# A change to a kernel

A Trainium2 kernel in Tile for eight cores. Each change is traced through the code before it is run; then its result is given, and at the end why.

## The reference

~~~python
import numpy as np
import jax
import jax.numpy as jnp
def _softmax(x, axis=-1):
    return jax.nn.softmax(x, axis=axis)
def _gelu(x):
    return jax.nn.gelu(x, approximate=True)
def _silu(x):
    return jax.nn.silu(x)
def _sigmoid(x):
    return jax.nn.sigmoid(x)
def _layernorm(x, axis=-1, eps=1e-05):
    m = jnp.mean(x, axis=axis, keepdims=True)
    v = jnp.var(x, axis=axis, keepdims=True)
    return (x - m) / jnp.sqrt(v + eps)
def _scatter_add(tgt, idx, src, axis=0):
    return tgt.at[idx].add(src)
def _segment_sum(src, seg, n):
    return jax.ops.segment_sum(src, seg, n)
kernel_name = 'mk_seq_postln_d1_jaxref_r4_0ffbc5'
def setup_float32(seed: int=0):
    np.random.seed(seed)
    _w = jnp.asarray
    def _L0_attn_setup():
        import math
        import jax, jax.numpy as jnp
        import numpy as np
        NUM_HEAD = 16
        EMB = 512
        HEAD_DIM = EMB // NUM_HEAD
        B, T = (2, 512)
        def get_slopes(n):
            start = 2 ** (-2 ** (-(math.log2(n) - 3)))
            return np.array([start * start ** i for i in range(n)], dtype=np.float32)
        key = jax.random.key(0)
        ks = jax.random.split(key, 5)
        x = jax.random.normal(ks[0], (B, T, EMB), jnp.float32)
        def w(k, scale=0.02):
            return jax.random.normal(k, (EMB, EMB), jnp.float32) * scale
        return {'x': x, 'Wq': w(ks[1]), 'bq': jnp.zeros((EMB,), jnp.float32), 'Wk': w(ks[2]), 'bk': jnp.zeros((EMB,), jnp.float32), 'Wv': w(ks[3]), 'bv': jnp.zeros((EMB,), jnp.float32), 'Wo': w(ks[4], scale=0.02 / math.sqrt(24)), 'bo': jnp.zeros((EMB,), jnp.float32)}
    _L0_attn_in = _L0_attn_setup()
    def _L0_ffn_setup():
        import jax, jax.numpy as jnp
        import numpy as np
        D_MODEL = 512
        D_FF = 2048
        N_EXPERTS = 4
        B, S = (2, 512)
        key = jax.random.key(0)
        ks = jax.random.split(key, 6)
        scale = 0.02
        return {'hidden_states': jax.random.normal(ks[0], (B, S, D_MODEL), dtype=jnp.float32), 'Wr': jax.random.normal(ks[1], (D_MODEL, N_EXPERTS), dtype=jnp.float32) * scale, 'br': jnp.zeros((N_EXPERTS,), dtype=jnp.float32), 'Wg': jax.random.normal(ks[2], (N_EXPERTS, D_MODEL, D_FF), dtype=jnp.float32) * scale, 'Wu': jax.random.normal(ks[3], (N_EXPERTS, D_MODEL, D_FF), dtype=jnp.float32) * scale, 'Wd': jax.random.normal(ks[4], (N_EXPERTS, D_FF, D_MODEL), dtype=jnp.float32) * scale}
    _L0_ffn_in = _L0_ffn_setup()
    _d = {'L0_attn_x': _L0_attn_in['x'], 'L0_attn_Wq': _L0_attn_in['Wq'], 'L0_attn_bq': _L0_attn_in['bq'], 'L0_attn_Wk': _L0_attn_in['Wk'], 'L0_attn_bk': _L0_attn_in['bk'], 'L0_attn_Wv': _L0_attn_in['Wv'], 'L0_attn_bv': _L0_attn_in['bv'], 'L0_attn_Wo': _L0_attn_in['Wo'], 'L0_attn_bo': _L0_attn_in['bo'], 'L0_ffn_Wr': _L0_ffn_in['Wr'], 'L0_ffn_br': _L0_ffn_in['br'], 'L0_ffn_Wg': _L0_ffn_in['Wg'], 'L0_ffn_Wu': _L0_ffn_in['Wu'], 'L0_ffn_Wd': _L0_ffn_in['Wd']}
    _x0 = _d['L0_attn_x']
    _d['L0_attn_x'] = jax.random.normal(jax.random.fold_in(jax.random.key(0), 1), (4, 512, 512), dtype=_x0.dtype)
    del _x0
    return _d
def reference_float32(L0_attn_x, L0_attn_Wq, L0_attn_bq, L0_attn_Wk, L0_attn_bk, L0_attn_Wv, L0_attn_bv, L0_attn_Wo, L0_attn_bo, L0_ffn_Wr, L0_ffn_br, L0_ffn_Wg, L0_ffn_Wu, L0_ffn_Wd):
    def _L0_attn_ref(x, Wq, bq, Wk, bk, Wv, bv, Wo, bo):
        import math
        import jax, jax.numpy as jnp
        import numpy as np
        NUM_HEAD = 16
        EMB = 512
        HEAD_DIM = EMB // NUM_HEAD
        B, T = (2, 512)
        def get_slopes(n):
            start = 2 ** (-2 ** (-(math.log2(n) - 3)))
            return np.array([start * start ** i for i in range(n)], dtype=np.float32)
        Bx, Tx, C = x.shape
        slopes = jnp.asarray(get_slopes(NUM_HEAD))
        def split_heads(y):
            return y.reshape(Bx, Tx, NUM_HEAD, HEAD_DIM).transpose(0, 2, 1, 3)
        q = split_heads(x @ Wq + bq)
        k = split_heads(x @ Wk + bk)
        v = split_heads(x @ Wv + bv)
        attn = jnp.einsum('bhqd,bhkd->bhqk', q, k) / jnp.sqrt(jnp.float32(HEAD_DIM))
        alibi = -slopes[:, None, None] * (Tx - 1 - jnp.arange(Tx, dtype=jnp.float32))[None, None, :]
        attn = attn + alibi
        causal = jnp.tril(jnp.ones((Tx, Tx), dtype=bool))[None, None]
        attn = jnp.where(causal, attn, jnp.finfo(jnp.float32).min)
        p = jax.nn.softmax(attn, axis=-1)
        out = jnp.einsum('bhqk,bhkd->bhqd', p, v).transpose(0, 2, 1, 3).reshape(Bx, Tx, C)
        return out @ Wo + bo
    def _L0_ffn_ref(hidden_states, Wr, br, Wg, Wu, Wd):
        import jax, jax.numpy as jnp
        import numpy as np
        D_MODEL = 512
        D_FF = 2048
        N_EXPERTS = 4
        B, S = (2, 512)
        b, s, d = hidden_states.shape
        x = hidden_states.reshape(-1, d)
        logits = x @ Wr + br
        probs = jax.nn.softmax(logits, axis=-1)
        top_w, top_idx = jax.lax.top_k(probs, 1)
        g = jnp.einsum('td,edf->tef', x, Wg)
        u = jnp.einsum('td,edf->tef', x, Wu)
        h = jax.nn.silu(g) * u
        y = jnp.einsum('tef,efd->ted', h, Wd)
        sel = jnp.take_along_axis(y, top_idx[:, :, None], axis=1)[:, 0]
        out = sel * top_w
        return out.reshape(b, s, d)
    x = L0_attn_x
    x = _layernorm(x + _L0_attn_ref(x, L0_attn_Wq, L0_attn_bq, L0_attn_Wk, L0_attn_bk, L0_attn_Wv, L0_attn_bv, L0_attn_Wo, L0_attn_bo), axis=-1)
    x = _layernorm(x + _L0_ffn_ref(x, L0_ffn_Wr, L0_ffn_br, L0_ffn_Wg, L0_ffn_Wu, L0_ffn_Wd), axis=-1)
    return x
_drawn_inputs = setup_float32
def setup_float32(seed=0):
    import zlib
    import numpy as np
    out = dict(_drawn_inputs(seed))
    spreads = {'L0_attn_bq': (0.0, 0.8),
     'L0_attn_bk': (0.0, 0.8),
     'L0_attn_bv': (0.0, 0.8),
     'L0_attn_bo': (0.0, 0.1),
     'L0_ffn_br': (0.0, 0.394)}
    factors = {'L0_attn_Wq': 8.0, 'L0_attn_Wk': 8.0, 'L0_attn_Wv': 4.601, 'L0_attn_Wo': 3.733}
    for name, (base, spread) in spreads.items():
        noise = np.random.default_rng([zlib.crc32(name.encode()), seed]).standard_normal(out[name].shape)
        drawn = base * np.exp(spread * noise) if base else spread * noise
        out[name] = jnp.asarray(drawn.astype(out[name].dtype))
    for name, factor in factors.items():
        out[name] = (out[name] * factor).astype(out[name].dtype)
    return out
def setup_inputs():
    return {k: jnp.asarray(v).astype(jnp.bfloat16) for k, v in setup_float32(0).items()}
def reference(**inputs):
    out = reference_float32(**{k: v.astype(jnp.float32) for k, v in inputs.items()})
    return jax.tree.map(lambda v: v.astype(jnp.bfloat16), out)
~~~

## The kernel

This version passes the check below.

~~~python
import math
import numpy as np
import ml_dtypes
import concourse.bass as bass
from concourse import mybir
from concourse.libnrt import (
    PhysicalAddress,
    get_dma_mask_from_physical,
    logical_to_physical_core_id,
)
from concourse.kernels.custom_comms.operand import DstId, remote_transfer
BF = mybir.dt.bfloat16
F32 = mybir.dt.float32
I32 = mybir.dt.int32
I16 = mybir.dt.int16
ALU = mybir.AluOpType
ACTF = mybir.ActivationFunctionType
AX = mybir.AxisListType
NEG = -1e30
FILL = (0, 0, 0, 0)
SLOPES = np.array([2.0 ** (-0.5 * (h + 1)) for h in range(16)], dtype=np.float32)
def input_shard_spec():
    return {
        "L0_attn_x": (("core_a", "core_b"), None, None),
        "L0_ffn_Wg": (None, None, "hbm"),
        "L0_ffn_Wu": (None, None, "hbm"),
        "L0_ffn_Wd": (None, "hbm", None),
    }
def _tile_of(c, t):
    return c if t == 0 else 3 - c
def _consts():
    base = np.zeros((2, 128, 768), np.float32)
    kaug = np.zeros((2, 128, 512), np.float32)
    p = np.arange(128)
    cm = np.zeros((2, 128, 256), np.float32)
    for c in range(2):
        order = [c, 1 - c, 3 - c, 2 + c]
        kpos = np.concatenate([t * 128 + p for t in order])
        for t, off, nk in ((0, 0, 256), (1, 256, 512)):
            q = _tile_of(c, t) * 128 + p
            k = kpos[:nk] if t == 0 else kpos.reshape(4, 128)[[0, 2, 1, 3]].reshape(-1)
            base[c, :, off : off + nk] = np.where(
                k[None, :] <= q[:, None], (k[None, :] - 256).astype(np.float32), NEG
            )
        ma = np.zeros(512)
        mb = np.zeros(512)
        if c == 0:
            ma[128:256] = NEG
        else:
            mb[384:512] = NEG
        for j in range(4):
            for r, v in enumerate((kpos - 256.0, np.ones(512), ma, mb)):
                kaug[c, 32 * j + r] = v
    tri = (p[:, None] < p[None, :]).astype(np.float32)
    e0 = np.zeros((128, 128))
    e0[0] = 1.0
    e01 = np.zeros((128, 128))
    e01[0:2] = 1.0
    offr = np.zeros((128, 8))
    offr[0] = np.tile([0.0, -512.0, 512.0, -1024.0], 2)
    offr[1] = np.tile([0.0, 1.0, 0.0, 1.0], 2)
    cst = np.concatenate([tri, np.ones((128, 128)), NEG * (p[:, None] > p[None, :]), e0, e01, offr], axis=1)
    fc = np.zeros((128, 64), np.float32)
    fc[:, 0:8] = np.tile([4.0, 3.0, 2.0, 1.0], 2)
    fc[:, 16:24] = np.tile([1.0, -1.0, 1.0, -1.0], 2)
    fc[:, 48] = -0.5
    for g in range(4):
        fc[:, 49 + g] = 1.0 / (math.sqrt(32.0) * SLOPES[4 * g + p // 32])
    fc[:, 24:32] = 128.0 * np.arange(8)[None, :] + p[:, None]
    iota = np.tile(np.arange(1024, dtype=np.int16)[None, :], (128, 1))
    b = ml_dtypes.bfloat16
    return base.astype(b), kaug.astype(b), cst.astype(b), fc, iota
def _phys(arm, r):
    return logical_to_physical_core_id(arm.logical - arm.logical % 8 + r, arm.node_id_4, trn_type="TRN2")
def _send(tcc, arm, jobs):
    transfers = []
    for r, mask, sem, src, dst in jobs:
        ph = _phys(arm, r)
        pa = PhysicalAddress.from_phys(ph)
        m = get_dma_mask_from_physical(arm.pa.phys, ph) & mask
        transfers.append(
            remote_transfer(
                dst_ids=[DstId(rid=pa.rid, pnc=pa.pnc)],
                dma_engine_mask=m,
                remote_sem=sem.sem,
                src=src,
                dst=dst,
            )
        )
    tcc.remote_dma_fused(transfers)
def kernel(tc, ins, outs):
    nc = tc.nc
    out = outs[0]
    x = ins["L0_attn_x"]
    Pool = mybir.EngineType.Pool
    ALL8 = [list(range(8))]
    d = {k.replace("L0_attn_", "").replace("L0_ffn_", ""): v for k, v in ins.items()}
    base_np, kaug_np, cst_np, fc_np, iota_np = _consts()
    base_d = nc.inline_tensor(base_np, name="c_base")
    kaug_d = nc.inline_tensor(kaug_np, name="c_kaug")
    ident_d = nc.inline_tensor(np.eye(128).astype(ml_dtypes.bfloat16), name="c_ident")
    cst_d = nc.inline_tensor(cst_np, name="c_cst")
    fc_d = nc.inline_tensor(fc_np, name="c_fc")
    iota_d = nc.inline_tensor(iota_np, name="c_iota")
    with tc.sbuf_pool(name="sb", bufs=1) as sb, tc.sbuf_pool(name="wk", bufs=2) as wk, tc.psum_pool(
        name="ps", bufs=1
    ) as ps, tc.manual_schedule(engines={mybir.EngineType.PE, mybir.EngineType.Activation, mybir.EngineType.DVE, mybir.EngineType.SP}):
        def S(shape, dt, name, tag=None):
            return sb.tile(shape, dt, name=name, tag=tag or name)
        rings = {}
        for tag, n in (("s", 2), ("t", 4), ("o", 2)):
            rings[tag] = [ps.tile([128, 512], F32, name=f"bank_{tag}{i}", tag=f"bank_{tag}{i}") for i in range(n)]
        def P(tag, dt=F32):
            bank = rings[tag].pop(0)
            rings[tag].append(bank)
            return bank if dt == F32 else bank[:].bitcast(BF)
        zt = S([128, 512], BF, "zt")
        nc.vector.memset(zt[:], 0.0)
        brow = S([128, 1032], BF, "brow")
        nc.vector.memset(brow[:], 0.0)
        def warm(n):
            for _ in range(n):
                bank = P("t")
                nc.tensor.matmul(bank[:], lhsT=zt[:, 0:128], rhs=zt[:], start=True, stop=True)
        for bank in rings["s"] + rings["o"] + rings["t"]:
            nc.tensor.matmul(bank[:], lhsT=zt[:, 0:128], rhs=zt[:], start=True, stop=True)
        ident_t = S([128, 128], BF, "ident")
        nc.scalar.dma_start(out=ident_t[:], in_=ident_d[:, :])
        ident = ident_t[:]
        wkk = S([128, 4, 512], BF, "wkk")
        nc.scalar.dma_start(out=wkk[:], in_=d["Wk"].rearrange("(k p) n -> p k n", p=128))
        wr = S([128, 4, 4], BF, "wr")
        pid_sp = nc.sync.partition_id()
        c = pid_sp % 2
        first_sp = pid_sp == 0
        xs = S([128, 2, 512], BF, "xs")
        for i, tl in enumerate((c, 3 - c)):
            nc.sync.dma_start(out=xs[:, i, :], in_=x[0, bass.ds(tl * 128, 128), :])
        bqk = S([128, 2, 4], BF, "bqk")
        nc.sync.dma_start(out=bqk[:, 1, :], in_=d["bk"].rearrange("(g p) -> p g", p=128))
        nc.sync.dma_start(out=bqk[:, 0, :], in_=d["bq"].rearrange("(g p) -> p g", p=128))
        fcs = S([128, 64], F32, "fcs")
        nc.scalar.dma_start(out=fcs[:], in_=fc_d[:, :])
        wq = S([128, 4, 512], BF, "wq")
        nc.sync.dma_start(out=wq[:], in_=d["Wq"].rearrange("(k p) n -> p k n", p=128))
        base = S([128, 768], BF, "base")
        nc.sync.dma_start(out=base[:], in_=base_d[bass.ds(c, 1), :, :].rearrange("o p n -> (o p) n"))
        wv = S([128, 4, 512], BF, "wv")
        cst = S([128, 648], BF, "cst")
        nc.gpsimd.dma_start(out=brow[0:1, 0:512], in_=d["bv"].rearrange("(o n) -> o n", o=1))
        qaugt = S([128, 4, 2, 128], BF, "qaugt")
        qaugm = [qaugt[:, g] for g in range(4)]
        kaug = S([128, 512], BF, "kaug")
        nc.gpsimd.dma_start(out=brow[0:1, 512:1024], in_=d["bo"].rearrange("(o n) -> o n", o=1))
        for i in range(2):
            nc.gpsimd.dma_start(
                out=brow[0:1, 1024 + 4 * i : 1028 + 4 * i], in_=d["br"].rearrange("(o n) -> o n", o=1)
            )
        KO = S([128, 4, 256], BF, "KO")
        KP = S([128, 4, 256], BF, "KP")
        XO = S([128, 2, 512], BF, "XO")
        gate = S([1, 64], BF, "gate")
        wo = S([128, 4, 512], BF, "wo")
        iota = S([128, 1024], I16, "iota")
        wg, wu, wd = [], [], []
        for e in range(4):
            wgu = S([128, 2, 4, 1024], BF, f"wgu{e}")
            wg.append(wgu[:, 0])
            wu.append(wgu[:, 1])
            wd.append(S([128, 8, 512], BF, f"wd{e}"))
        def load_gu(r, hf):
            for e in (2 * r, 2 * r + 1):
                for w, src in ((wg[e], d["Wg"]), (wu[e], d["Wu"])):
                    nc.sync.dma_start(
                        out=w[:, :, 512 * hf : 512 * hf + 512],
                        in_=src[e, :, 512 * hf : 512 * hf + 512].rearrange("(k p) n -> p k n", p=128),
                    )
        def load_d(r):
            for e in (2 * r, 2 * r + 1):
                nc.sync.dma_start(out=wd[e][:], in_=d["Wd"][e].rearrange("(f p) n -> p f n", p=128))
        def load_early():
            nc.sync.dma_start(out=gate[0:1, 0:32], in_=KO[0:1, 0, 0:32])
            nc.sync.dma_start(out=wv[:], in_=d["Wv"].rearrange("(k p) n -> p k n", p=128))
            nc.sync.dma_start(out=cst[:], in_=cst_d[:, :])
            nc.sync.dma_start(out=kaug[:], in_=kaug_d[bass.ds(c, 1), :, :].rearrange("o p n -> (o p) n"))
            nc.sync.dma_start(out=wr[:], in_=d["Wr"].rearrange("(k p) n -> p k n", p=128))
        def load_first():
            nc.sync.dma_start(out=gate[0:1, 0:32], in_=VP[0:1, 0, 0, 0:32])
            nc.sync.dma_start(out=wo[:], in_=d["Wo"].rearrange("(k p) n -> p k n", p=128))
            nc.sync.dma_start(out=iota[:], in_=iota_d[:, :])
            load_gu(0, 0)
            load_gu(1, 0)
            load_gu(0, 1)
        def load_second():
            nc.sync.dma_start(out=gate[0:1, 32:64], in_=XO[0:1, 0, 0:32])
            load_gu(1, 1)
            load_d(0)
            load_d(1)
        tri = cst[:, 0:128]
        ones = cst[:, 128:256]
        msk = cst[:, 256:384]
        e0 = cst[:, 384:512]
        e01 = cst[:, 512:640]
        offr = cst[:, 640:648]
        QTz = [S([128, 4, 256], BF, f"QTz{g}") for g in range(4)]
        for g in range(4):
            nc.vector.memset(QTz[g][:].rearrange("p j n -> p (j n)"), 0.0)
        nc.vector.memset(qaugt[:].rearrange("p g t n -> p (g t n)"), 0.0)
        nc.vector.memset(qaugt[:].rearrange("p g t (j n) -> p (g t j) n", n=32)[:, :, 0:1], 1.0)
        for t in range(2):
            nc.vector.memset(
                qaugt[:, :, t, :].rearrange("p g (j n) -> p g j n", n=32)[:, :, :, 2 + t : 3 + t], 1.0
            )
        bf32 = S([128, 2, 4], F32, "bf32")
        nc.vector.tensor_copy(out=bf32[:, 1, :], in_=bqk[:, 1, :])
        nc.vector.tensor_tensor(out=bf32[:, 0, :], in0=bqk[:, 0, :], in1=fcs[:, 49:53], op=ALU.mult)
        VO = S([128, 2, 16, 33], BF, "VO")
        VP = S([128, 2, 16, 33], BF, "VP")
        nc.vector.memset(VO[:, :, :, 32:33], 1.0)
        xT = S([128, 4, 256], BF, "xT")
        for half in range(2):
            pt = P("o", BF)
            for q in range(4):
                k, i = 2 * half + q // 2, q % 2
                nc.tensor.transpose(pt[:, 128 * q : 128 * q + 128], xs[:, i, 128 * k : 128 * k + 128], ident)
            dst = xT[:, 2 * half : 2 * half + 2, :].rearrange("p k n -> p (k n)")
            if half == 0:
                nc.scalar.copy(out=dst, in_=pt[:, 0:512])
            else:
                nc.vector.tensor_copy(out=dst, in_=pt[:, 0:512])
        QT = [S([128, 256], BF, f"QT{g}") for g in range(4)]
        def kblk(g, sl):
            return (KP if sl % 2 else KO)[:, g, 128 * (sl // 2) : 128 * (sl // 2) + 128]
        def vblk(sl, h):
            return (VP if sl % 2 else VO)[:, sl // 2, h, :]
        def kproj(g):
            pk = P("t")
            for k in range(4):
                nc.tensor.matmul(
                    pk[:, 0:256], lhsT=wkk[:, k, 128 * g : 128 * g + 128], rhs=xT[:, k, :], start=k == 0, stop=k == 3
                )
            if g != 1:
                nc.scalar.activation(
                    out=KO[:, g, :], in_=pk[:, 0:256], func=ACTF.Identity, bias=bf32[:, 1, g : g + 1], scale=1.0
                )
            else:
                nc.vector.tensor_scalar(
                    out=KO[:, g, :], in0=pk[:, 0:256], scalar1=bf32[:, 1, g : g + 1], scalar2=None, op0=ALU.add
                )
        def qproj(g):
            pq = P("t")
            for k in range(4):
                nc.tensor.matmul(
                    pq[:, 0:256], lhsT=wq[:, k, 128 * g : 128 * g + 128], rhs=xT[:, k, :], start=k == 0, stop=k == 3
                )
            qb = bf32[:, 0, g : g + 1]
            qs = fcs[:, 49 + g : 50 + g]
            if g == 0:
                nc.scalar.activation(
                    out=QTz[g][0:32, 0, :], in_=pq[0:32, 0:256], func=ACTF.Identity, bias=bf32[0:32, 0, g : g + 1],
                    scale=fcs[0:32, 49 + g : 50 + g],
                )
                nc.scalar.activation(out=QT[g][:], in_=pq[:, 0:256], func=ACTF.Identity, bias=qb, scale=qs)
                for j in range(1, 4):
                    r = slice(32 * j, 32 * j + 32)
                    (nc.vector if j == 1 else nc.gpsimd).tensor_copy(out=QTz[g][r, j, :], in_=QT[g][r, :])
            else:
                nc.scalar.activation(out=QT[g][:], in_=pq[:, 0:256], func=ACTF.Identity, bias=qb, scale=qs)
                for j in range(4):
                    r = slice(32 * j, 32 * j + 32)
                    nc.gpsimd.tensor_copy(out=QTz[g][r, j, :], in_=QT[g][r, :])
        def vproj(i):
            pv = P("t")
            for k in range(4):
                nc.tensor.matmul(
                    pv[:], lhsT=xT[:, k, 128 * i : 128 * i + 128], rhs=wv[:, k, :], start=k == 0, stop=False
                )
            nc.tensor.matmul(pv[:], lhsT=e0, rhs=brow[:, 0:512], start=False, stop=True)
            nc.scalar.copy(out=VO[:, i, :, 0:32], in_=pv[:].rearrange("p (h e) -> p h e", e=32))
        def smax(g, j, t):
            n, o = ((256, 0), (512, 256))[t]
            r = slice(32 * j, 32 * j + 32)
            pa = P("s")
            q = slice(128 * t, 128 * t + 128)
            m = n // 2
            lh = QTz[g][:, j, q]
            if FILL[g] and t == 0:
                nc.tensor.matmul(
                    pa[:, 0 : FILL[g]], lhsT=zt[:, 0:128], rhs=zt[:, 0 : FILL[g]], start=True, stop=True
                )
            for n2, kk in enumerate((KO, KP)):
                rh = kk[:, g, 0:m]
                nc.tensor.matmul(pa[:, m * n2 : m * n2 + m], lhsT=lh, rhs=rh, start=n2 == 0, stop=n2 == 1)
            junk = wk.tile([128, 512], BF, name="junk", tag="junk", bufs=4)
            nc.vector.tensor_tensor_reduce(
                out=junk[:, 0:n], in0=pa[:, 0:n], in1=base[:, o : o + n], scale=-1.0,
                scalar=3e38, op0=ALU.add, op1=ALU.min, accum_out=qaugm[g][:, t, 32 * j + 1 : 32 * j + 2],
            )
        qa = [None] * 4
        def augT(g, pt=None):
            pt = P("o", BF) if pt is None else pt[:].bitcast(BF)
            for t in range(2):
                nc.tensor.transpose(pt[:, 128 * t : 128 * t + 128], qaugm[g][:, t, :], ident)
            qa[g] = S([128, 256], BF, f"qa{g}")
            if g > 0:
                nc.vector.tensor_copy(out=qa[g][:], in_=pt[:, 0:256])
            else:
                nc.scalar.copy(out=qa[g][:], in_=pt[:, 0:256])
        EX = {}
        def expo_qk(g, u, banks, which, js=range(4)):
            w = 256 if u == 0 else 128
            qs = slice(256 - w, 256)
            for b2 in range(2):
                bl = 2 * u + b2
                kb = slice(128 * bl, 128 * bl + 128)
                pairs = {"q": (QT[g], kblk(g, bl)), "a": (qa[g], kaug[:, kb])}
                for n in which:
                    src, lh = pairs[n]
                    for j in js:
                        r = slice(32 * j, 32 * j + 32)
                        nc.tensor.matmul(
                            banks[j][:, w * b2 : w * b2 + w], lhsT=lh[r], rhs=src[r, qs],
                            start=(b2 == 0 and n == "q"), stop=False,
                        )
        def expo_end(g, u, banks, js=range(4)):
            for j in js:
                nc.tensor.matmul(banks[j][:, 0:128], lhsT=ident, rhs=msk, start=False, stop=True)
            for j in js:
                n = 512 if u == 0 else 256
                e = wk.tile([128, n], BF, name=f"e{u}", tag=f"e{u}", bufs=12 if u == 0 else 8)
                nc.scalar.activation(out=e[:], in_=banks[j][:, 0:n], func=ACTF.Exp, scale=float(SLOPES[4 * g + j]))
                EX[g, u, j] = e
        def expo2(g, u, jp):
            banks = {j: P("t") for j in (2 * jp, 2 * jp + 1)}
            expo_qk(g, u, banks, "qa", banks)
            expo_end(g, u, banks, list(banks))
        def expo(g, u, banks=None):
            banks = banks or [P("t") for _ in range(4)]
            expo_qk(g, u, banks, "qa")
            expo_end(g, u, banks)
        OT = S([128, 4, 2, 128], BF, "OT")
        ON = {}
        def pv(g, ts=(0, 1), po=None, norm=True):
            po = po or P("o")
            pov = po[:, 0:264].rearrange("p (t j e) -> p t j e", t=2, e=33)
            for j in range(4):
                h = 4 * g + j
                e0, e1 = EX[g, 0, j], EX[g, 1, j]
                parts = (
                    ((e0[:, 0:128], 0), (e0[:, 256:384], 1)),
                    ((e0[:, 128:256], 0), (e0[:, 384:512], 1), (e1[:, 0:128], 2), (e1[:, 128:256], 3)),
                )
                for t in ts:
                    for n, (lh, bl) in enumerate(parts[t]):
                        nc.tensor.matmul(
                            pov[:, t, j, :], lhsT=lh, rhs=vblk(bl, h), start=n == 0, stop=n == len(parts[t]) - 1
                        )
            if norm:
                pv_norm(g, ts, po)
        def pv_norm(g, ts, po):
            pov = po[:, 0:264].rearrange("p (t j e) -> p t j e", t=2, e=33)
            w = slice(ts[0], ts[-1] + 1)
            n = len(ts)
            rec = wk.tile([128, 2, 4, 1], F32, name="rec", tag="rec")
            nc.vector.reciprocal(out=rec[:, w], in_=pov[:, w, :, 32:33])
            on = wk.tile([128, 2, 4, 32], BF, name="on", tag="on")
            nc.vector.tensor_tensor(
                out=on[:, w], in0=pov[:, w, :, 0:32], in1=rec[:, w].to_broadcast([128, n, 4, 32]), op=ALU.mult
            )
            for t in ts:
                ON[g, t] = on
        def pvB(g, ts=(0, 1), pt=None):
            pt = P("o", BF) if pt is None else pt[:].bitcast(BF)
            for t in ts:
                nc.tensor.transpose(
                    pt[:, 128 * t : 128 * t + 128], ON[g, t][:, t].rearrange("p j e -> p (j e)"), ident
                )
            a, b = 128 * ts[0], 128 * ts[-1] + 128
            dst = OT[:, g].rearrange("p t n -> p (t n)")[:, a:b]
            if g in (0, 2) or ts[0]:
                nc.scalar.copy(out=dst, in_=pt[:, a:b])
            else:
                nc.vector.tensor_copy(out=dst, in_=pt[:, a:b])
        def inter(g, **others):
            for i in range(8):
                smax(g, i // 2, i % 2)
                for f in others.get(f"u{i}", ()):
                    f()
        L = lambda f, *a: (lambda: f(*a))
        s_all, t_all, o_all = list(rings["s"]), list(rings["t"]), list(rings["o"])
        rings["s"] = s_all + [o_all[1]]
        rings["o"] = [o_all[0]]
        t5 = []
        with tc.collective(
            replica_groups=ALL8, shared_outs=[KP[:], VP[:]], sems=3, alternate_barrier_sems=True
        ) as cc:
            def send_k(h2):
                hs = slice(2 * h2, 2 * h2 + 2)
                for arm in tc.SwitchCoreId([Pool], n=512):
                    rank = arm.logical % 8
                    _send(cc, arm, [(rank ^ 1, 0xFFFF, cc.sems[h2], KO[:, hs], KP[:, hs])])
            kproj(0)
            kproj(1)
            send_k(0)
            load_early()
            qproj(0)
            kproj(2)
            kproj(3)
            send_k(1)
            cc.wait_inc(cc.sems[0], 16, acquire=[KP[:, 0:2]])
            cc.wait_inc(cc.sems[1], 16, acquire=[KP[:, 2:4]])
            def send_v():
                for arm in tc.SwitchCoreId([Pool], n=512):
                    rank = arm.logical % 8
                    _send(cc, arm, [(rank ^ 1, 0xFFFF, cc.sems[2], VO[:], VP[:])])
                cc.wait_inc(cc.sems[2], 16, acquire=[VP[:]])
            inter(0, u1=[L(qproj, 1)], u4=[L(qproj, 2)], u6=[L(vproj, 0)])
            inter(
                1, u0=[L(vproj, 1), send_v], u2=[L(augT, 0), lambda: rings["t"].extend(t5)],
                u3=[L(expo, 0, 0)], u5=[L(qproj, 3)],
            )
        load_first()
        inter(2, u1=[L(expo, 0, 1)], u2=[L(augT, 1)], u5=[L(expo, 1, 0)], u6=[L(pv, 0)], u7=[L(pvB, 0)])
        inter(3, u1=[L(expo, 1, 1)], u2=[L(augT, 2)], u5=[L(expo, 2, 0)], u6=[lambda: pv(1, po=o_all[0], norm=False)])
        expo2(2, 1, 0)
        augT(3, o_all[1])
        pv_norm(1, (0, 1), o_all[0])
        expo2(2, 1, 1)
        t_all = list(rings["t"])
        rings["s"], rings["o"] = s_all, o_all
        s0, s1 = s_all
        o0, o1 = o_all
        t0, t1, t2, t3 = t_all
        b30 = [t0, s0, s1, o1]
        expo_qk(3, 0, b30, "q")
        expo_qk(3, 0, b30, "a")
        expo_end(3, 0, b30)
        pw = {0: o0, 1: o1}
        def wo_start(t):
            nc.tensor.matmul(pw[t][:], lhsT=e0, rhs=brow[:, 512:1024], start=True, stop=False)
            nc.tensor.matmul(pw[t][:], lhsT=ident, rhs=xs[:, t, :], start=False, stop=False)
        def wo_mm(t, *gs):
            for g in gs:
                nc.tensor.matmul(pw[t][:], lhsT=OT[:, g, t, :], rhs=wo[:, g, :], start=False, stop=g == 3)
        def lst(r):
            st = wk.tile([128, 6], F32, name="st", tag="st")
            nc.vector.bn_stats(out=st[:], in_=r)
            return st
        def lrs(st):
            mv = wk.tile([128, 2], F32, name="mv", tag="mv")
            rs = wk.tile([128, 2], F32, name="rs", tag="rs")
            nc.vector.bn_aggr(out=mv[:], in_=st[:])
            nc.vector.tensor_scalar(out=rs[:, 1:2], in0=mv[:, 1:2], scalar1=1e-5, scalar2=None, op0=ALU.add)
            nc.gpsimd.tensor_tensor(out=rs[:, 0:1], in0=rs[:, 1:2], in1=fcs[:, 48:49], op=ALU.pow)
            return mv, rs
        wo_start(0)
        wo_mm(0, 0)
        expo(3, 1, [t1, t2, t3, t0])
        pvB(1, pt=s1)
        pv(2, po=s0)
        wo_mm(0, 1)
        pv(3, (0,), po=t1)
        wo_start(1)
        pvB(2, pt=s1)
        pvB(3, (0,), pt=s0)
        pv(3, (1,), po=t2)
        wo_mm(1, 0)
        wo_mm(0, 2, 3)
        stA = lst(pw[0][:])
        wo_mm(1, 1)
        pvB(3, (1,), pt=t3)
        wo_mm(1, 2, 3)
        def lapply(dst, r, mv, rs):
            nc.vector.tensor_scalar(
                out=dst, in0=r, scalar1=mv[:, 0:1], scalar2=rs[:, 0:1], op0=ALU.subtract, op1=ALU.mult
            )
        def lapply_act(dst, r, mv, rs):
            nb = wk.tile([128, 1], F32, name="nb", tag="nb")
            nc.vector.scalar_tensor_tensor(
                out=nb[:], in0=mv[:, 0:1], scalar=-1.0, in1=rs[:, 0:1], op0=ALU.mult, op1=ALU.mult
            )
            nc.scalar.activation(out=dst, in_=r, func=ACTF.Identity, bias=nb[:], scale=rs[:, 0:1])
        first_act = nc.scalar.partition_id() == 0
        x1 = S([128, 2, 512], BF, "x1")
        mrA = lrs(stA)
        stB = lst(pw[1][:])
        warm(8)
        mx = S([128, 4, 1], F32, "mx")
        nmx = S([128, 2, 1], F32, "nmx")
        sc = S([128, 4, 4], F32, "sc")
        sm = S([128, 4, 1], F32, "sm")
        oh = S([128, 4, 4], F32, "oh")
        ohs = S([128, 4, 4], BF, "ohs")
        pj = S([128, 4, 4], F32, "pj")
        ps_ = S([128, 4, 1], F32, "ps_")
        ex = S([128, 2, 4], F32, "ex")
        tw = S([128, 2, 1], F32, "tw")
        cnt = S([1, 4], I32, "cnt")
        Pm = [S([128, 4, 512], BF, f"Pm{r}") for r in range(2)]
        XT = S([128, 4, 4, 128], BF, "XT", "wq")
        XPs = [x1[:, 0, :], x1[:, 1, :], XO[:, 0, :], XO[:, 1, :]]
        pl = P("o")
        pr = P("o")
        def ra(i, act):
            pt = P("t", BF)
            for k in range(4):
                nc.tensor.transpose(pt[:, 128 * k : 128 * k + 128], XPs[i][:, 128 * k : 128 * k + 128], ident)
            dst = XT[:, i].rearrange("p k n -> p (k n)")
            if act:
                nc.scalar.copy(out=dst, in_=pt[:, 0:512])
            else:
                nc.vector.tensor_copy(out=dst, in_=pt[:, 0:512])
        def rl(i):
            o = pl[:, 4 * i : 4 * i + 4]
            nc.tensor.matmul(o, lhsT=e0, rhs=brow[:, 1024:1028], start=True, stop=False)
            for k in range(4):
                nc.tensor.matmul(o, lhsT=XT[:, i, k, :], rhs=wr[:, k, :], start=False, stop=k == 3)
        def rd(i):
            nc.vector.tensor_tensor_reduce(
                out=pj[:, i, :], in0=pr[:, 4 * i : 4 * i + 4], in1=oh[:, i, :], scale=1.0, scalar=0.0,
                op0=ALU.mult, op1=ALU.add, accum_out=ps_[:, i],
            )
        def rb(*ii):
            plv = pl[:, 0:16].rearrange("p (i e) -> p i e", e=4)
            w = slice(ii[0], ii[-1] + 1)
            n = len(ii)
            nc.vector.tensor_reduce(out=mx[:, w], in_=plv[:, w], axis=AX.X, op=ALU.max)
            for i in ii:
                nc.vector.scalar_tensor_tensor(
                    out=sc[:, i, :], in0=plv[:, i, :], scalar=mx[:, i], in1=fcs[:, 0:4], op0=ALU.is_equal, op1=ALU.mult
                )
            nc.vector.tensor_reduce(out=sm[:, w], in_=sc[:, w], axis=AX.X, op=ALU.max)
            nc.vector.tensor_tensor(
                out=ohs[:, w], in0=sc[:, w], in1=sm[:, w].to_broadcast([128, n, 4]), op=ALU.is_equal
            )
            if ii[0]:
                for i in range(2):
                    rd(i)
        def rb2(*ii):
            for i in ii:
                nc.vector.scalar_tensor_tensor(
                    out=oh[:, i, :], in0=sc[:, i, :], scalar=sm[:, i], in1=fcs[:, 16:20], op0=ALU.is_equal, op1=ALU.mult
                )
            for i in ii:
                if i < 2:
                    nc.vector.tensor_scalar(out=nmx[:, i], in0=mx[:, i], scalar1=-1.0, scalar2=None, op0=ALU.mult)
        def rc(i):
            o = pr[:, 4 * i : 4 * i + 4]
            nc.tensor.matmul(o, lhsT=e01, rhs=offr[:, 0:4], start=True, stop=False)
            for i2 in range(i):
                nc.tensor.matmul(o, lhsT=ones, rhs=ohs[:, i2, :], start=False, stop=False)
            nc.tensor.matmul(o, lhsT=tri, rhs=ohs[:, i, :], start=False, stop=True)
        def rp(i, r):
            nc.vector.tensor_scalar(
                out=Pm[r][:, i, :], in0=iota[:, 512 * r : 512 * r + 512], scalar1=ps_[:, i], scalar2=None,
                op0=ALU.is_equal,
            )
        with tc.collective(replica_groups=ALL8, shared_outs=[XO[:]], sems=2, alternate_barrier_sems=True) as cc:
            def send_x1(t):
                for arm in tc.SwitchCoreId([Pool], n=512):
                    rank = arm.logical % 8
                    _send(cc, arm, [(rank ^ 1, 0xFFFF, cc.sems[t], x1[:, t], XO[:, t])])
            lapply_act(x1[:, 0, :], pw[0][:], *mrA)
            send_x1(0)
            mrB = lrs(stB)
            lapply(x1[:, 1, :], pw[1][:], *mrB)
            send_x1(1)
            for t in range(2):
                cc.wait_inc(cc.sems[t], 16, acquire=[XO[:, t]])
        ra(0, True)
        warm(2)
        ra(1, False)
        warm(1)
        ra(2, True)
        rl(0)
        rl(1)
        rb(0, 1)
        rb2(0, 1)
        ra(3, True)
        warm(1)
        rl(2)
        rc(0)
        rc(1)
        rl(3)
        load_second()
        rb(2, 3)
        for i in range(2):
            nc.scalar.activation(
                out=ex[:, i, :], in_=pl[:, 4 * i : 4 * i + 4], func=ACTF.Exp, bias=nmx[:, i], accum_out=tw[:, i]
            )
        dum = S([128, 1], F32, "dum")
        nc.scalar.activation(out=dum[:], in_=fcs[:, 48:49], func=ACTF.Silu)
        warm(4)
        pc = P("t")
        for i in range(4):
            nc.tensor.matmul(pc[:, 0:4], lhsT=ones, rhs=ohs[:, i, :], start=i == 0, stop=i == 3)
        rc(2)
        rc(3)
        rp(0, 0)
        nc.vector.tensor_scalar(out=cnt[:], in0=pc[0:1, 0:4], scalar1=1.0, scalar2=None, op0=ALU.max)
        rb2(2, 3)
        for i in range(2, 4):
            rd(i)
        for i in range(1, 4):
            rp(i, 0)
        nb4 = S([128, 8], F32, "nb4")
        nc.vector.tensor_copy(out=nb4[:, 0:4], in_=pc[:, 0:4])
        for i in range(4):
            rp(i, 1)
        warm(3)
        srs = {}
        one = nc.tensor.to_reg(1)
        neg = nc.tensor.to_reg(-1)
        def load_counts(*es):
            ns = [
                nc.values_load(
                    cnt[0:1, e : e + 1], engines=(mybir.EngineType.PE,), min_val=1, max_val=512,
                    skip_runtime_bounds_check_because="a count of at most 512 tokens, clamped to at least 1",
                )
                for e in es
            ]
            for e in es:
                srs[e] = nc.tensor.shape_register(e)
            nc.tensor.move_shape(
                [srs[e] for e in es], [[(one if e % 2 == 0 else neg, n)] for e, n in zip(es, ns)]
            )
        def view(ap, e):
            v = ap[:, 0:512] if e % 2 == 0 else ap[:, 511::-1]
            return v.shape_from_register(srs[e])
        PTt = [S([128, 2, 512], BF, f"PT{b}", f"QTz{b}") for b in range(2)]
        PT = [PTt[b // 2][:, b % 2, :] for b in range(4)]
        Xs = [[S([128, 512], BF, f"Xs{r}{k}", None) for k in range(4)] for r in range(2)]
        Y = [[None] * 4, [None] * 4]
        H = [[None] * 8, [None] * 8]
        def permute(r):
            for k in range(4):
                px = P("s" if k < 2 else "o")
                for e in (2 * r, 2 * r + 1):
                    for i in range(4):
                        nc.tensor.matmul(
                            view(px, e),
                            lhsT=XPs[i][:, 128 * k : 128 * k + 128],
                            rhs=view(Pm[r][:, i, :], e),
                            start=i == 0,
                            stop=i == 3,
                        )
                if k % 2 == 0:
                    nc.scalar.copy(out=Xs[r][k][:], in_=px[:])
                else:
                    nc.vector.tensor_copy(out=Xs[r][k][:], in_=px[:])
        posr = S([128, 512], I16, "posr")
        def pos_rows():
            pz = P("o")
            for i in range(4):
                for n, part in enumerate((psh, psl)):
                    nc.tensor.matmul(
                        pz[:, 128 * i : 128 * i + 128], lhsT=part[:, i].to_broadcast([128, 128]), rhs=ident,
                        start=n == 0, stop=n == 1,
                    )
            nc.vector.tensor_copy(out=posr[:], in_=pz[:])
        def ptrans(n):
            nc.vector.tensor_scalar(
                out=PT[n], in0=posr[:], scalar1=fcs[:, 24 + n : 25 + n], scalar2=None, op0=ALU.is_equal
            )
        def gu(r, f):
            pg = P("s")
            pu = P("t")
            for e in (2 * r, 2 * r + 1):
                for pp, w in ((pg, wg[e]), (pu, wu[e])):
                    for k in range(4):
                        nc.tensor.matmul(
                            view(pp, e), lhsT=w[:, k, 128 * f : 128 * f + 128], rhs=view(Xs[r][k], e),
                            start=k == 0, stop=k == 3,
                        )
            sg = wk.tile([128, 512], BF, name="sg", tag="sg")
            nc.scalar.activation(out=sg[:], in_=pg[:], func=ACTF.Silu)
            H[r][f] = wk.tile([128, 512], BF, name="H", tag=f"e{1 - r}", bufs=12 if r else 8)
            nc.vector.tensor_tensor(out=H[r][f][:], in0=pu[:], in1=sg[:], op=ALU.mult)
        Y1 = [S([128, 1536], BF, f"Y1{q}", ("wgu1", "wgu2", "wgu3", "wq")[q]) for q in range(4)]
        def down(r, q, py):
            for e in (2 * r, 2 * r + 1):
                for f in range(8):
                    nc.tensor.matmul(
                        view(py, e), lhsT=wd[e][:, f, 128 * q : 128 * q + 128], rhs=view(H[r][f], e),
                        start=f == 0, stop=f == 7,
                    )
            if r:
                nc.scalar.copy(
                    out=Y1[q][:, bass.ds(shift, 1024)].rearrange("p (n c) -> p n c", n=2),
                    in_=py[:].rearrange("p (n c) -> p n c", n=1).to_broadcast([128, 2, 512]),
                )
            elif q:
                merge(q, py)
        def merge(q, py):
            nc.vector.copy_predicated(out=Y1[q][:, 512:1024], mask=mgap[:, 0, :], data=py[:])
        def gap_masks():
            nc.vector.tensor_scalar(
                out=mgap[:, 0, :], in0=iota[:, 0:512], scalar1=nb4[:, 0:1], scalar2=None, op0=ALU.is_ge
            )
            nc.vector.scalar_tensor_tensor(
                out=mgap[:, 1, :], in0=iota[:, 0:512], scalar=nb4[:, 7:8], in1=mgap[:, 0, :],
                op0=ALU.is_lt, op1=ALU.mult,
            )
            nc.vector.tensor_scalar(
                out=mgap[:, 0, :], in0=mgap[:, 1, :], scalar1=-1.0, scalar2=1.0, op0=ALU.mult, op1=ALU.add
            )
        xh = S([128, 2, 512], BF, "xh", "QTz2")
        xl = S([128, 2, 512], BF, "xl", "QTz3")
        def scale_x1():
            for t in range(2):
                nc.vector.tensor_scalar(
                    out=xh[:, t], in0=x1[:, t], scalar1=tw[:, t], scalar2=None, op0=ALU.mult
                )
                nc.vector.scalar_tensor_tensor(
                    out=xl[:, t], in0=x1[:, t], scalar=tw[:, t], in1=xh[:, t], op0=ALU.mult, op1=ALU.subtract
                )
        def ytr(pt, b, qs):
            for q in qs:
                nc.tensor.transpose(
                    pt[:, 128 * q : 128 * q + 128], Y1[q][:, 512 + 128 * b : 640 + 128 * b], ident
                )
        load_counts(0, 1, 2, 3)
        permute(0)
        permute(1)
        sh = S([1, 1], I32, "sh")
        pos2 = S([128, 4, 1], F32, "pos2")
        psh = S([128, 4, 1], BF, "psh")
        psl = S([128, 4, 1], BF, "psl")
        mgap = S([128, 2, 512], I16, "mgap", "wkk")
        nc.vector.tensor_tensor(out=nb4[:, 4:5], in0=nb4[:, 0:1], in1=nb4[:, 3:4], op=ALU.add)
        nc.vector.tensor_scalar(out=nb4[:, 7:8], in0=nb4[:, 1:2], scalar1=-1.0, scalar2=512.0, op0=ALU.mult, op1=ALU.add)
        nc.vector.tensor_scalar(out=nb4[:, 5:6], in0=nb4[:, 4:5], scalar1=-512.0, scalar2=None, op0=ALU.add)
        nc.vector.tensor_scalar(out=nb4[:, 6:7], in0=nb4[:, 4:5], scalar1=-1024.0, scalar2=None, op0=ALU.add)
        nc.vector.tensor_copy(out=sh[:], in_=nb4[0:1, 4:5])
        nc.vector.scalar_tensor_tensor(
            out=pos2[:], in0=ohs[:, :, 2:3], scalar=nb4[:, 5:6], in1=ps_[:], op0=ALU.mult, op1=ALU.add
        )
        nc.vector.scalar_tensor_tensor(
            out=pos2[:], in0=ohs[:, :, 3:4], scalar=nb4[:, 6:7], in1=pos2[:], op0=ALU.mult, op1=ALU.add
        )
        eps2 = S([128, 2, 1], F32, "eps2")
        nc.vector.scalar_tensor_tensor(out=eps2[:], in0=tw[:], scalar=1e-5, in1=tw[:], op0=ALU.mult, op1=ALU.mult)
        nc.vector.tensor_copy(out=psh[:], in_=pos2[:])
        nc.vector.tensor_tensor(out=psl[:], in0=pos2[:], in1=psh[:], op=ALU.subtract)
        for f2 in range(0, 8, 2):
            for r in range(2):
                for f in (f2, f2 + 1):
                    gu(r, f)
                    if r and f % 2:
                        if f == 1:
                            pos_rows()
                            gap_masks()
                        if f == 3:
                            scale_x1()
                        ptrans(f // 2)
        nc.scalar.activation(out=dum[:], in_=fcs[:, 24:25], func=ACTF.Sqrt)
        shift = nc.values_load(
            sh[0:1, 0:1], engines=(mybir.EngineType.Activation, mybir.EngineType.DVE), min_val=0, max_val=512,
            skip_runtime_bounds_check_because="a sum of two counts of at most 512 tokens together",
        )
        Z = S([128, 2, 4, 2, 512], BF, "Z", "wgu0")
        nc.gpsimd.memset(Z[:].rearrange("p a b i n -> p (a b i n)").bitcast(F32), 0.0)
        banks = [o0, o1, t0, t1]
        for n, (r, q) in enumerate(((0, 0), (1, 0), (1, 1), (0, 1), (1, 2), (1, 3), (0, 2))):
            down(r, q, banks[n % 4])
            if n == 1:
                merge(0, o0)
        YSm = S([128, 4, 256], BF, "YSm", "Pm0")
        YSl = [S([128, 2, 256], BF, f"YSl{n}", f"PT{2 + n}x") for n in range(2)]
        pa = [bank[:].bitcast(BF) for bank in (s0, s1, t2, t3)]
        up = {2: o0, 0: s0, 3: s1, 1: t1}
        pl2 = [bank[:].bitcast(BF) for bank in (o1, t0)]
        def resid(i):
            for n, part in enumerate((xh, xl)):
                nc.tensor.matmul(up[i][:], lhsT=ident, rhs=part[:, i], start=n == 0, stop=False)
        down(0, 3, t1)
        for b in range(4):
            ytr(pa[b], b, range(2))
            nc.scalar.copy(out=YSm[:, b, :], in_=pa[b][:, 0:256])
        def late(q):
            for b in range(4):
                o = 256 * (b % 2) + 128 * (q - 2)
                nc.tensor.transpose(
                    pl2[b // 2][:, o : o + 128], Y1[q][:, 512 + 128 * b : 640 + 128 * b], ident
                )
        late(2)
        ysend = S([128, 2, 512], BF, "ysend", "xs")
        R = S([128, 2, 512], BF, "R", "wv")
        fin = S([128, 2, 512], BF, "fin")
        def unperm_m(i, bs=range(4)):
            for b in bs:
                nc.tensor.matmul(
                    up[i][:, 0:256], lhsT=PT[b][:, 128 * i : 128 * i + 128], rhs=YSm[:, b, :],
                    start=b == 0 and i >= 2, stop=False,
                )
        def unperm_q(i):
            for b in range(4):
                nc.tensor.matmul(
                    up[i][:, 256:512], lhsT=PT[b][:, 128 * i : 128 * i + 128], rhs=YSl[b // 2][:, b % 2, :],
                    start=False, stop=b == 3 and i >= 2,
                )
            if i == 2:
                nc.scalar.copy(out=ysend[:, 0, :], in_=up[i][:])
            if i == 3:
                nc.vector.tensor_copy(out=ysend[:, 1, :], in_=up[i][:])
        unperm_m(2, (0, 1))
        late(3)
        nc.vector.tensor_copy(out=YSl[0][:].rearrange("p b n -> p (b n)"), in_=pl2[0][:, 0:512])
        nc.scalar.copy(out=YSl[1][:].rearrange("p b n -> p (b n)"), in_=pl2[1][:, 0:512])
        unperm_m(2, (2, 3))
        resid(0)
        with tc.collective(replica_groups=ALL8, shared_outs=[R[:], Z[:]], sems=10, alternate_barrier_sems=True) as cc:
            sd = [S([128, 1], F32, f"sd{t}") for t in range(2)]
            mvs = [S([128, 2], F32, f"mv{t}") for t in range(2)]
            def ln2a(t):
                st = lst(up[t][:])
                nc.vector.bn_aggr(out=mvs[t][:], in_=st[:])
                nc.scalar.activation(out=sd[t][:], in_=mvs[t][:, 1:2], func=ACTF.Sqrt, bias=eps2[:, t])
            def ln2b(t):
                rs = wk.tile([128, 1], F32, name="rs2", tag="rs2")
                nc.vector.reciprocal(out=rs[:], in_=sd[t][:])
                lapply(fin[:, t, :], up[t][:], mvs[t], rs)
            def send_r(t):
                for arm in tc.SwitchCoreId([Pool], n=512):
                    rank = arm.logical % 8
                    _send(cc, arm, [(rank ^ 1, 0xFFFF, cc.sems[t], ysend[:, t], R[:, t])])
            def recv_r(t):
                cc.wait_inc(cc.sems[t], 16, acquire=[R[:, t]])
                nc.tensor.matmul(up[t][:], lhsT=ident, rhs=R[:, t], start=False, stop=True)
            unperm_q(2)
            send_r(0)
            unperm_m(0)
            unperm_q(0)
            unperm_m(3, (0, 1))
            recv_r(0)
            ln2a(0)
            unperm_m(3, (2, 3))
            unperm_q(3)
            send_r(1)
            resid(1)
            unperm_m(1)
            unperm_q(1)
            recv_r(1)
            def send_z(t):
                for arm in tc.SwitchCoreId([Pool], n=512):
                    rank = arm.logical % 8
                    b, c_ = rank // 2, rank % 2
                    dst = Z[:, t, b, c_ if t == 0 else 1 - c_, :]
                    if rank:
                        _send(cc, arm, [(0, 0xFFFF, cc.sems[2 + 4 * t + b], fin[:, t], dst)])
            def wait_z(t):
                for arm in tc.SwitchCoreId([Pool], n=512):
                    if arm.logical % 8 == 0:
                        for b in range(4):
                            cc.wait_inc(cc.sems[2 + 4 * t + b], 32 if b == 1 else 16, acquire=[Z[:, t, b]])
            def out_own(t):
                r = 384 * t
                nc.sync.dma_start(out=out[0, r : r + 128, :], in_=fin[:, t, :], cond=first_sp)
            def outs_z(t):
                for b in (0, 2, 3, 1):
                    eng, first = ((nc.sync, first_sp), (nc.scalar, first_act))[b in (1, 2)]
                    if b == 0:
                        eng.dma_start(out=out[0, 128 + 128 * t : 256 + 128 * t, :], in_=Z[:, t, 0, 1 - t], cond=first)
                        continue
                    eng.dma_start(
                        out=out[b, 256 * t : 256 * t + 256, :].rearrange("(i p) n -> p i n", p=128),
                        in_=Z[:, t, b],
                        cond=first,
                    )
            ln2b(0)
            out_own(0)
            send_z(0)
            ln2a(1)
            ln2b(1)
            wait_z(0)
            outs_z(0)
            send_z(1)
            out_own(1)
            wait_z(1)
        outs_z(1)
~~~

## The check

Each version is built for the chip and then run in the instruction-level simulator with its race detector on. The run must end, and the outputs must be finite and agree with the reference within bounds. A version can fail by a data race, a semaphore race, a deadlock, NaN or inf, wrong values, a read of memory that it has not written, or a refusal by the build. The simulator fills memory that was never written with NaN and refuses most reads of bytes that still belong to an earlier tile. Tile gives a tile its slot at its first write; tiles of one tag take their slots in the order in which the code first writes them, while other ready work may be reordered; a deadlock over slots is found when the kernel is built. The race detector takes semaphore waits and drains, with what follows from them, as order. Queue order serves between TensorE's matmuls and transposes, except in the row-tile case below; on another engine it does not order a compute instruction's write after an earlier compute instruction's read, whatever the distance. It also counts as data races, when nothing orders them, two engines on one PSUM bank and 32-partition quadrant, reads included; two matmuls from different row tiles of one tiling mode into one bank and quadrant; and two Pool instructions in which different Q7 cores both read or both write the same 16 partitions, the cores being counted from each operand's start partition. A wait on an engine's compute instruction covers its earlier compute instructions. Most reads of SBUF or PSUM bytes last written under another tensor's name are refused, padding included.

## Change 1, to the kernel above

~~~diff
--- before.py
+++ after.py
@@ -307,6 +307,7 @@
             else:
                 nc.scalar.copy(out=qa[g][:], in_=pt[:, 0:256])
         EX = {}
+        MSKP = 2
         def expo_qk(g, u, banks, which, js=range(4)):
             w = 256 if u == 0 else 128
             qs = slice(256 - w, 256)
@@ -320,15 +321,21 @@
                         r = slice(32 * j, 32 * j + 32)
                         nc.tensor.matmul(
                             banks[j][:, w * b2 : w * b2 + w], lhsT=lh[r], rhs=src[r, qs],
-                            start=(b2 == 0 and n == "q"), stop=False,
+                            start=(b2 == 0 and n == "q"), stop=(b2 == 1 and n == "a" and g < MSKP),
                         )
         def expo_end(g, u, banks, js=range(4)):
-            for j in js:
-                nc.tensor.matmul(banks[j][:, 0:128], lhsT=ident, rhs=msk, start=False, stop=True)
+            if g >= MSKP:
+                for j in js:
+                    nc.tensor.matmul(banks[j][:, 0:128], lhsT=ident, rhs=msk, start=False, stop=True)
             for j in js:
                 n = 512 if u == 0 else 256
                 e = wk.tile([128, n], BF, name=f"e{u}", tag=f"e{u}", bufs=12 if u == 0 else 8)
                 nc.scalar.activation(out=e[:], in_=banks[j][:, 0:n], func=ACTF.Exp, scale=float(SLOPES[4 * g + j]))
+                if g < MSKP:
+                    nc.gpsimd.affine_select(
+                        out=e[:, 0:128], in_=e[:, 0:128], pattern=[[1, 128]], compare_op=ALU.is_ge, fill=0.0, base=0,
+                        channel_multiplier=-1,
+                    )
                 EX[g, u, j] = e
         def expo2(g, u, jp):
             banks = {j: P("t") for j in (2 * jp, 2 * jp + 1)}
~~~

### Trace

1. Hunks in order.
   - `MSKP = 2` selects groups 0 and 1, that is heads 0 to 7.
   - In `expo_qk`, `stop` becomes true on the `b2 == 1`, `n == "a"` matmul when g < 2. It touches the "t" banks.
   - In `expo_end`, the `ident` by `msk` matmul into `banks[j][:, 0:128]` is skipped for g < 2.
   - After the Exp, `nc.gpsimd.affine_select` rewrites `e[:, 0:128]` in place in SBUF, tags `e0` (12 slots) and `e1` (8 slots). No semaphore or shape changes.

2. Which axis is which? The matmul has `lhsT=lh[r]` from `kblk`, so the output partition is the key, and `rhs=src[r, qs]` makes the column the query. `msk` is `NEG * (p[:, None] > p[None, :])`, so entries with key partition p > query column n were masked. The select evaluates 0 + n·1 − p ≥ 0 and keeps p ≤ n. At p=0, n=0 the value is 0, kept. At p=64, n=63 it is −1, filled with 0. At p=127, n=127 it is 0, kept. The kept set is exact.

3. Are columns 0:128 the diagonal block in both u? For u=0, w=256, bl=0 holds tile c and columns 0:128 are the t=0 queries, tile c. For u=1, w=128, qs=128:256, bl=2 holds tile 3−c and the queries are tile 3−c. Both are diagonal. In u=0 the columns 128:256 are t=1 queries against tile c, which is wholly in the past. Block 1 in u=0 gets its mask from `kaug` rows `ma`/`mb`, untouched. The geometry closes.

4. Do the flags still accumulate correctly? For u=0, j=0 the order is q into 0:256 with start, a into 0:256, q into 256:512 without start, a into 256:512 with stop. The start clears the bits of the whole bank on the written quadrants, so the later block overwrites and then adds. The Trainium skill page "PSUM — Partial Sum Buffer" says `last_mm` has no observable effect. Columns 0:256 see no stop of their own, but formerly 256:512 saw none either, because the mask matmul covered only 0:128. Stop placement changes no value.

5. Does losing the full-row matmul expose a row-tile clash? Bank j receives only matmuls with rows 32j:32j+32, so one row tile per bank during one expo. When a bank comes back for another use, the new writer must wait for the Exp that reads it, and that Exp waits for the last matmul, whose wait covers the earlier ones. Closed.

6. Is the Pool operand legal? `e` is a bf16 SBUF tile of 128 partitions, and no PSUM operand is involved. Input and output have the same start partition, so each Q7 core handles its own 16 partitions. Reads after it are the `pv` matmuls with `e0[:, 0:128]` and `e1[:, 0:128]`, which depend on the select's write through tile tracking. The Exp writes and Pool rewrites the same bytes, also tracked. No core reads what another core wrote.

7. Can Pool stall the ring? The first selects come from `expo(0, 0)` at u3 of `inter(1)`, after `send_v` and its wait on `cc.sems[2]`. That wait depends on the peer's VO send, and VO comes from `vproj(0)` and `vproj(1)`, issued before. Nothing needed for the VO send depends on a select. Group 0 takes 4 e0 and 4 e1 slots, group 1 another 4 and 4, freed by `pv(0)` and `pv(1)`. Group 2's e0 takes 12 in all; group 2's e1 reuses group 0's after `pv(0)`. `pv(0)` at u6 of `inter(2)` needs only selects already traced. No cycle appears.

8. What values does the Exp now see? `smax` takes in1=`base`, where future keys hold NEG, so `accum_out` is minus the maximum over permitted keys only. A future key is no longer pushed down by −1e30 before the Exp. Its argument is slope·(score' + kpos − max permitted). Head 0 has slope 2^−0.5 = 0.7071. For the first query of tile 0 the only permitted key is 0. Key 127 then gives 0.7071·127 = 89.8 from position alone, plus the difference of the two scaled content scores.

9. How large is the content part? Wq and Wk have scale 0.02·8 = 0.16 and 512 inputs of unit variance, so each q and k component has standard deviation near 0.16·22.6 = 3.6, before biases of 0.8. The dot product over 32 components divided by sqrt(32) has a standard deviation near 13 or 14. The argument is then about 89.8 ± 19 for that pair. FP32 overflows near 88.7, and bf16 has nearly the same range. A middle pair, query 0 and key 64, has 45 ± 19, seldom over. Last pairs such as query 126, key 127 have 0.7 plus content, safe. Head 1, slope 0.5, has 63.5 ± 19 at the far corner and can also cross. Across the early queries, the keys above 100, the tiles and four batches, many entries exceed 88.7. So inf is written into `e[:, 0:128]` by the Exp on these inputs.

10. Does the select erase it? It is a fill and not a product, so a position with p > n becomes 0.0 even from inf, and the permitted positions are at most about 1. The matmuls of `pv` would see finite numbers and final outputs would be right. But the check counts NaN or inf on the way, and the Exp's own written result holds inf before the select runs. The former code kept −1e30 in the argument so every Exp was finite.

11. Weighing. Mask geometry, flags, bank order, Pool legality and slots close. The one standing fault is the overflow in the Exp of head 0 (and likely head 1), which depends on data and not on schedule, and is met at the first `expo(0, 0)`. The remaining doubt is whether an inf that is immediately overwritten counts. The forecast is a stop on a non-finite intermediate.

Verdict before the run: it produces NaN or inf (chance of passing: 19 in 100).

### Result

The version produced NaN or inf.

~~~text
concourse.bass_interp.WorkerFailure: Worker process crashed during simulation: 1 (exit code 1), 2 (exit code 1), 3 (exit code 1), 4 (exit code 1), 5 (exit code 1), 6 (exit code 1), 7 (exit code 1), 8 (exit code 1)
Worker 1 raised bass_rust.NonfiniteError: dt.float32@bank_t1_108_set:[[512, 128], [1, 512]]_acted has 23 nonfinite elements, 0.03509521484375%
(The other workers' errors are in this exception's `raised`, and on stderr.)
~~~

## Trying a fix

Steps 8 and 9 found it. Worker 1's 23 nonfinite elements, 0.03509521484375% of 128 by 512, come from the unmasked Exp over `bank_t1`. A repair must bound columns 0:128 before the Exp, so that the select keeps replacing the mask in both groups.

~~~diff
--- before.py
+++ after.py
@@ -330,4 +330,8 @@
             for j in js:
                 n = 512 if u == 0 else 256
+                if g < MSKP:
+                    nc.vector.tensor_scalar(
+                        out=banks[j][:, 0:128], in0=banks[j][:, 0:128], scalar1=60.0, scalar2=None, op0=ALU.min
+                    )
                 e = wk.tile([128, n], BF, name=f"e{u}", tag=f"e{u}", bufs=12 if u == 0 else 8)
                 nc.scalar.activation(out=e[:], in_=banks[j][:, 0:n], func=ACTF.Exp, scale=float(SLOPES[4 * g + j]))
~~~

With the bank capped at 60, the largest slope gives an Exp argument of 42.4, finite in bf16. Permitted entries exceed 0 only by the bf16 rounding of the row maximum, so the cap leaves them alone, and the select zeroes the rest. The new risk is a VectorE write in PSUM between the matmuls and the Exp; Tile should order it by bank, and program order admits no cycle. A fault around the Pool selects could still have been hidden. Chance of passing: 87 in 100.

The patched version passed the check.

The pass confirms that bounding columns 0:128 before the Exp is enough, and that the selects bring no fault which the check finds; the patched version was not run on a chip. The patch cures the fault: 0.7071 × 60 = 42.4 is the largest capped argument. Both groups keep the select. The cap changes no value that `pv` reads, since it acts only on entries that the select zeroes. It gives up the direct step from matmul to Exp, since a VectorE instruction on each bank now stands between them.

## Why change 1 failed

The rule comes from the check and the result: a NaN or inf that an activation writes fails the run, even where a later instruction would overwrite it. Before the change, `rhs=msk` added NEG to the future keys, so their Exp gave 0. The maximum from `smax` never covered those keys.

On a chip only the checker objects: the select fills positions with p > n instead of multiplying them, and `pv` reads the tile after it. Not run.

The trace in hindsight. Steps 8 to 10 decided it: the maximum excludes future keys, the argument can pass 88.7, and the inf exists before the fill. Nine `P("t")` calls from `kproj(0)` to `vproj(1)` come before `expo(0, 0)`, so its first bank is t1. That fits the forecast, though the trace did not count the banks; the activation is then likely head 0. The result settles the doubt left in step 11. The patched version keeps the select in both groups and passes, in line with the findings on mask geometry, Pool legality and slots.

Step 7 is false where it treats the `cc.wait_inc` on `cc.sems[2]` as a wait that the selects stand behind ("after `send_v` and its wait"); that the count comes from the peer's VO send is true. By default `cc.wait_inc` executes nothing and holds no engine; later accesses to `VP` wait. Its finding that no stall arises still stands.

To carry over. When a mask moves from before an Exp to a select after it, check whether the subtracted maximum covers the masked positions. If it does not, bound their exponent with position and content terms, since an inf that the Exp writes counts even when it is overwritten next. A cap on the argument keeps the Exp finite if it lies below the overflow near 88.7, and leaves the permitted values alone if it lies above every permitted argument.
